# A change to a kernel

A Trainium2 kernel in raw Bass. Each change is traced through the code before it is run; then its result is given, and at the end why.

## The inputs

The reference program's inputs, by name, type and shape:

~~~text
x: float32 [3125, 256]
src: int32 [53125]
dst: int32 [53125]
edge_type_16: int32 [53125]
edge_weight: float32 [53125]
L0_gnn_thetas: float32 [3, 256, 256]
L0_gnn_phis: float32 [3, 256, 256]
L0_gnn_gammas: float32 [3, 256]
L0_gnn_betas: float32 [3, 256]
L1_gnn_basis1: float32 [8, 256, 256]
L1_gnn_att1: float32 [16, 8]
L1_gnn_root1: float32 [256, 256]
L1_gnn_bias1: float32 [256]
L1_gnn_ln1_g: float32 [256]
L1_gnn_ln1_b: float32 [256]
L1_gnn_basis2: float32 [8, 256, 256]
L1_gnn_att2: float32 [16, 8]
L1_gnn_root2: float32 [256, 256]
L1_gnn_bias2: float32 [256]
L1_gnn_ln2_g: float32 [256]
L1_gnn_ln2_b: float32 [256]
L2_gnn_W: float32 [256, 256]
L2_gnn_b: float32 [256]
L3_gnn_Wqkv: float32 [256, 768]
L3_gnn_bqkv: float32 [768]
L3_gnn_ln_attn_g: float32 [256]
L3_gnn_ln_attn_b: float32 [256]
L3_gnn_ln_res_g: float32 [256]
L3_gnn_ln_res_b: float32 [256]
L3_gnn_W_in: float32 [256, 1024]
L3_gnn_b_in: float32 [1024]
L3_gnn_W_out: float32 [1024, 256]
L3_gnn_b_out: float32 [256]
~~~

## The kernel

This version passes the check below. Parts that the changes do not touch are left out, as marked.

~~~python
import itertools
from contextlib import ExitStack, contextmanager
import numpy as np
import concourse.bass as bass
from concourse import mybir
from concourse.alu_op_type import AluOpType as ALU
FP32 = mybir.dt.float32
BF16 = mybir.dt.bfloat16
FP16 = mybir.dt.float16
I32 = mybir.dt.int32
ACT = mybir.ActivationFunctionType
AX = mybir.AxisListType
P = 128
N = 3125
D = 256
E = 53125
TILES = -(-N // P)
ROWS = TILES * P
LAST = N - (TILES - 1) * P
STEPS = -(-E // P // 8) * 8
SLOTS = P * STEPS
TAIL = E - (P - 1) * STEPS
GROUP = 8
GROUPS = STEPS // GROUP
RING = 4
LAYERS = 3
# ... lines 27 to 32 stand in the diff
EPS = 1e-5
NEG = -1e30
ROUND = 12582912.0
BLOCK_BITS = 7
NODE_BITS = 12
BITS = P // GROUP
PIECES = 4
PIECE = 12
APART = 1024.0
OTHER_MIDDLE = 2048.0
SERIAL = itertools.count()
def buffer(stack, nc, name, cols, dt=FP32):
    return stack.enter_context(nc.sbuf_tensor(f"{name}_{next(SERIAL)}", [P, cols], dt))
# ... lines 46 to 52 left out
def phase(nc, *names):
    with ExitStack() as stack:
        sems = [stack.enter_context(nc.semaphore(f"{n}_{next(SERIAL)}")) for n in names]
# ... lines 56 to 63 left out
def counted_steps(engine, sem):
    done = itertools.count(1)
    def then(instruction):
        instruction.then_inc(sem, 1)
        engine.wait_ge(sem, next(done))
    return then
def span(at, width):
    return slice(at, at + width)
def later(g):
    return not isinstance(g, int) or g >= 2
def bulk(ap, tiles=TILES):
    return ap.rearrange("p (a d) -> p a d", a=tiles)
def constants(nc, env):
    with ExitStack() as stack, phase(nc, "filled", "shaped", "grouped", "copied", "step", "turned") as \
            (filled, shaped, grouped, copied, step, turned), nc.Block() as block:
        own, bit, bits = buffer(stack, nc, "own", 1, I32), buffer(stack, nc, "bit", 1, I32), buffer(stack, nc, "bits", GROUP * BITS, BF16)
        @block.gpsimd
        def _(pool):
            pool.memset(env.ident[:], 0.0).then_inc(filled, 1)
# ... lines 83 to 108 left out
        def _(act):
            act.wait_ge(shaped, 3)
            nc.scalar.copy(env.ident16[:], env.ident[:]).then_inc(copied, 1)
# ... lines 112 to 155 left out
def edge_order(nc, env, order, target, given):
    col_a1, col_b = env.col_a1, env.col_b
    with ExitStack() as stack:
# ... lines 159 to 317 left out
        with ExitStack() as inner:
# ... lines 319 to 322 left out
            with phase(nc, *names) as (cut_high, cut, looked_up, picked, placed), \
                    nc.Block() as block:
                def part_of(g):
# ... lines 326 to 397 left out
        last, crosses = si("last", TILES), si("crosses", TILES)
# ... lines 399 to 431 left out
    body = RING * group
# ... lines 433 to 515 left out
        def sb(what, cols, dt=FP32):
# ... lines 517 to 520 left out
        self.last = sb("last", TILES, I32)
# ... lines 522 to 529 left out
    def spread_ends(self, nc, env, dram=None, nodes=()):
        order = self
# ... lines 532 to 577 left out
        self.inverse = buffer(stack, nc, f"{name}_inverse", TILES)
        self.root_inverse = buffer(stack, nc, f"{name}_root_inverse", TILES)
def shared(stack, nc):
    env = Env()
    def sb(name, cols, dt=FP32):
        return buffer(stack, nc, name, cols, dt)
    env.bank = [stack.enter_context(nc.psum_tensor(f"bank{i}", [P, 512], FP32)) for i in range(8)]
    env.ident, env.ident16, env.ones = sb("ident", P), sb("ident16", P, BF16), sb("ones", P)
    env.after, env.before = sb("after", P), sb("before", P)
    env.iota_p, env.iota_steps, env.own = sb("iota_p", P, BF16), sb("iota_steps", STEPS, FP16), sb("own", 1)
    env.iota_a1, env.inv_a1 = sb("iota_a1", TILES), sb("inv_a1", TILES)
    env.tmp = sb("tmp", STEPS)
    env.own_group, env.code, env.own_code = sb("own_group", GROUP * P, BF16), sb("code", P, BF16), sb("own_code", GROUP * P, BF16)
    env.six, env.ones16 = sb("six", 1), sb("ones16", 1, BF16)
    return env
def edge_buffers(stack, nc, env):
    env.col_a1, env.col_b = buffer(stack, nc, "col_a1", STEPS), buffer(stack, nc, "col_b", STEPS)
def edge_pass(nc, env, order, table, states, fold, tail, loads=(), prepare=None, spare=None, lent_rows=None, beside=None, mixing=None):
    with ExitStack() as stack:
        held_rows = 0 if lent_rows is None else min(RING, lent_rows[:].shape[1] // (GROUP * D))
        rows = [lent_rows[:, b * GROUP * D:(b + 1) * GROUP * D] for b in range(held_rows)] \
            + [buffer(stack, nc, "rows", GROUP * D) for _ in range(RING - held_rows)]
        lent = 0 if spare is None else min(RING, spare[:].shape[1] // (GROUP * D))
# ... lines 601 to 703 left out
def tile_at(values, a, tiles=1):
    return values[:, a * D:(a + tiles) * D]
class FinishRelational:
    def __init__(self, nc, order, own, bias, y, stats):
        self.nc, self.order, self.own, self.bias, self.y, self.stats = nc, order, own, bias, y, stats
    def prepare(self, then):
        then(self.nc.vector.tensor_tensor(out=bulk(self.own[:]), in0=bulk(self.own[:]), in1=over_tiles(self.bias[:]), op=ALU.add))
        then(self.nc.vector.tensor_tensor(out=self.own[:], in0=self.own[:], in1=self.y[:], op=ALU.add))
class FinishNormalised:
    def __init__(self, nc, order, own, bias, x, stats):
        self.nc, self.order, self.own, self.bias = nc, order, own, bias
    def prepare(self, then):
        then(self.nc.vector.tensor_tensor(out=bulk(self.own[:]), in0=bulk(self.own[:]), in1=over_row(self.order.root_inverse[:]), op=ALU.mult))
        then(self.nc.vector.tensor_tensor(out=bulk(self.own[:]), in0=bulk(self.own[:]), in1=over_tiles(self.bias[:]), op=ALU.add))
def over_tiles(row, tiles=TILES):
# ... lines 719 to 725 left out
def halves(w, cols):
    return w[:].rearrange("p (s o) -> p s o", s=2)
def by_halves(dram):
    return dram.rearrange("(s p) o -> p s o", p=P)
# ... lines 730 to 737 left out
        factor, offset = buffer(stack, nc, "factor", TILES), buffer(stack, nc, "offset", TILES)
        chunks = TILES // CHUNK
# ... lines 740 to 811 left out
    def __init__(self, big, at=0):
        self.big, self.at = big, at
    def take(self, cols, dt=FP32):
# ... lines 815 to 821 left out
        self.nc, self.env, self.order, self.big = nc, env, order, big
        lent = Lent(big[:])
        self.z, self.col_a, self.col_b = lent.take(STEPS * BITS, BF16), lent.take(STEPS), lent.take(STEPS)
        self.spot, self.lent = lent.take(STEPS), lent
        self.at = big[:, big[:].shape[1] - STEPS:]
# ... lines 827 to 836 left out
        lent = Lent(self.sort.big[:], self.sort.lent.at)
# ... lines 838 to 840 left out
        self.bits_made, self.hot, self.turned, self.copied, self.tallied, self.summed, self.totalled = sems
        nc, env, sort, order = self.sort.nc, self.sort.env, self.sort, self.sort.order
        bits_made, hot, turned, copied, tallied, summed, totalled = sems
# ... lines 844 to 846 left out
            def body(g, h):
                if later(g):
                    pe.wait_ge(copied, g - 1)
                nc.tensor.transpose(turn_bank[h][:, 0:P], sort.z[:, g * P:(g + 1) * P], env.ident16[:]).then_inc(turned, 1)
                pe.wait_ge(hot, 2 * g + 2)
                for u in range(GROUP):
                    last = nc.tensor.matmul(env.bank[2][:, 0:TILES], self.hot_b[h][:, u * P:(u + 1) * P], self.hot_a[h][:, u * TILES:(u + 1) * TILES],
                                            start=g == 0 and u == 0,
                                            stop=g == GROUPS - 1 and u == GROUP - 1)
                last.then_inc(tallied, 1)
# ... lines 857 to 863 left out
            def body(g, h):
                act.wait_ge(turned, g + 1)
                nc.scalar.copy(sort.z[:, g * P:(g + 1) * P], turn_bank[h][:, 0:P]).then_inc(copied, 1)
# ... lines 867 to 874 left out
        nc, sort, order, part = self.sort.nc, self.sort, self.sort.order, self.part
        then = counted_steps(dve, self.bits_made)
        then(nc.vector.tensor_single_scalar(part, order.node[:], BLOCK_BITS, op=ALU.logical_shift_right))
        then(nc.vector.tensor_scalar(out=sort.col_a, in0=part, scalar1=1.0, scalar2=None, op0=ALU.add))
# ... lines 879 to 885 left out
        then(nc.vector.tensor_tensor(out=order.row[:], in0=order.row[:], in1=part, op=ALU.bitwise_or))
    def group(self, dve, g, h):
        nc, env, sort = self.sort.nc, self.sort.env, self.sort
# ... lines 889 to 893 left out
        nc, env, order = self.sort.nc, self.sort.env, self.sort.order
# ... lines 895 to 911 left out
        def sb(name, cols, dt=FP32):
# ... lines 913 to 918 left out
        self.step, self.rooted, self.hot, self.used, self.opened, self.opened_row, self.masked_ends, self.summed, self.kept = sems
    def tensor(self, pe):
        nc, env = self.sort.nc, self.sort.env
# ... lines 922 to 935 left out
        nc, env, order = self.sort.nc, self.sort.env, self.sort.order
# ... lines 937 to 942 left out
        nc, env, order = self.sort.nc, self.sort.env, self.sort.order
        first, second, third, fourth = folds
        n_blk, n_stp, l_blk, l_stp, end, crosses = self.n_blk, self.n_stp, self.l_blk, self.l_stp, self.end, self.crosses
        then = counted_steps(dve, self.step)
# ... lines 947 to 951 left out
        then(nc.vector.tensor_scalar(out=order.inverse[:], in0=order.count[:], scalar1=1.0, scalar2=None, op0=ALU.add))
        then(nc.vector.reciprocal(order.inverse[:], order.inverse[:]))
        then(nc.vector.tensor_scalar(out=order.some[:], in0=order.count[:], scalar1=1.0, scalar2=None, op0=ALU.min))
# ... lines 955 to 962 left out
        then(nc.vector.tensor_tensor(out=end[:], in0=order.start[:], in1=order.count[:], op=ALU.add))
        then(nc.vector.tensor_scalar(out=end[:], in0=end[:], scalar1=-1.0, scalar2=0.0, op0=ALU.add, op1=ALU.max))
        locate(end, l_blk, l_stp)
        then(nc.vector.tensor_copy(order.last[:], end[:]))
        then(nc.vector.tensor_tensor(out=crosses[:], in0=l_blk[:], in1=n_blk[:], op=ALU.is_gt))
        then(nc.vector.tensor_tensor(out=crosses[:], in0=crosses[:], in1=order.some[:], op=ALU.mult))
        then(nc.vector.scalar_tensor_tensor(out=l_blk[:], in0=l_blk[:], scalar=1.0, in1=crosses[:], op0=ALU.add, op1=ALU.mult))
        then(nc.vector.tensor_scalar(out=order.end_block[:], in0=l_blk[:], scalar1=-1.0, scalar2=None, op0=ALU.add))
# ... lines 971 to 980 left out
        then(nc.vector.tensor_scalar(out=order.keep[:], in0=env.bank[0][:, 0:STEPS], scalar1=-1.0, scalar2=1.0, op0=ALU.mult, op1=ALU.add))
        then(nc.vector.tensor_reduce(out=self.open_all[:], in_=order.keep[:], axis=AX.X, op=ALU.min))
# ... lines 983 to 1053 left out
            def body(g, h):
                compare(g, h)
                tally(g, h)
                rank(g, h)
                look_up(g, h)
# ... lines 1059 to 1063 left out
            def body(g, h):
                for s in range(2):
                    act.wait_ge(self.code_met, 2 * g + s + 1)
                    if s == 0 and later(g):
                        act.wait_ge(self.tallied, g - 1)
                    nc.scalar.activation(self.hot_b[h][:, s * half:(s + 1) * half], self.code_bank[s][:, 0:half], ACT.Relu,
                                         bias=env.six[:, 0:1]).then_inc(self.hot_block, 1)
                for s in range(2):
                    act.wait_ge(self.crossed, 2 * g + s + 1)
                    if s == 0 and later(g):
                        act.wait_ge(self.looked_up, g - 1)
                    nc.scalar.activation(self.hot_r[h][:, s * half:(s + 1) * half], self.code_bank[s][:, 0:half], ACT.Relu,
                                         bias=env.six[:, 0:1]).then_inc(self.hot_row, 1)
                act.wait_ge(self.added, g + 1)
                if later(g):
                    act.wait_ge(self.looked_up, g - 1)
                nc.scalar.copy(bulk(self.high_low[h][:], GROUP)[:, :, 0:TILES], bulk(self.part[h][:], GROUP)).then_inc(self.cut_high, 1)
# ... lines 1081 to 1141 left out
class MoveTargets:
# ... lines 1143 to 1160 left out
            def body(g, h):
                pe.wait_ge(self.hot, g + 1)
                for u in range(GROUP):
                    pe.wait_ge(self.marked, g * GROUP + u + 1)
                    for i in range(PIECES):
                        last = nc.tensor.matmul(env.bank[i][:, 0:STEPS], self.marks[h][i][:, u * P:(u + 1) * P],
                                                self.hot_step[h][:, u * STEPS:(u + 1) * STEPS],
                                                start=g == 0 and u == 0,
                                                stop=g == GROUPS - 1 and u == GROUP - 1)
                last.then_inc(self.used, 1)
# ... lines 1171 to 1173 left out
            def body(g, h):
                act.wait_ge(self.block_made, g + 1)
                for u in range(GROUP):
                    for i in range(1, PIECES):
                        last = nc.scalar.activation(self.marks[h][i][:, u * P:(u + 1) * P], self.hot_block[h][:, u * P:(u + 1) * P], ACT.Copy,
                                                    scale=self.pieces[i][:, g * GROUP + u:g * GROUP + u + 1])
                    last.then_inc(self.marked, 1)
# ... lines 1181 to 1223 left out
    PREPARED = 4 + 2 + 6 + 3 + 2
    def behind(self, dve):
# ... lines 1226 to 1229 left out
        done = itertools.count(MoveTargets.PREPARED + 1)
# ... lines 1231 to 1246 left out
BLOCK = 4
# ... lines 1248 to 1250 left out
def block_of(turned, s, b):
    at = s * ROWS + b * BLOCK * P
# ... lines 1253 to 1258 left out
def load_relative(sp, loaded, weights, theta, phi):
    of = weights[:].rearrange("p (s o) -> p s o", s=2)
    sp.dma_start(of[:, :, 0:D], by_halves(theta)).then_inc(loaded, 16)
    sp.dma_start(of[:, :, D:], by_halves(phi)).then_inc(loaded, 16)
def first_rows(nc, env, x, turned, staged, weights, theta, phi, floor, states, table, sort):
    banks = 4
    of = weights[:].rearrange("p (s o) -> p s o", s=2)
# ... lines 1266 to 1312 left out
def relative_turn(nc, env, order, states, tail, best, turned, agg, weights, gain, shift, after, table=None, x=None, stats=None, given_x=None):
    picks = 4
    row = order.shut_row
    with ExitStack() as stack:
# ... lines 1317 to 1323 left out
        with phase(nc, *names) as sems, nc.Block() as block:
            tail_turned, cleared, scanned, back, carried, marked, picked, joined, summed, bent, counted, \
                step, variance, rooted, ready, made, filled, kept, stored, blanked, loaded = sems[:21]
# ... lines 1327 to 1338 left out
            def _(pe):
                def own_part(b):
                    if b >= 2:
                        pe.wait_ge(bent, 2 * (b - 1))
                    for s in range(2):
                        for k in range(2):
                            at = (2 * k + 1) * D + s * P
# ... lines 1346 to 1351 left out
                def add_best(a):
                    b, at = a // BLOCK, a % BLOCK
                    final = at == BLOCK - 1 or a == TILES - 1
# ... lines 1355 to 1392 left out
            def _(act):
# ... lines 1394 to 1398 left out
                nc.scalar.activation(factor[:], factor[:], ACT.Sqrt).then_inc(rooted, 1)
# ... lines 1400 to 1405 left out
            def _(dve):
# ... lines 1407 to 1424 left out
                for a in range(TILES):
# ... lines 1426 to 1428 left out
                    nc.vector.scalar_tensor_tensor(out=tile_at(best, a), in0=pick_bank(a), scalar=order.stays[:, a:a + 1],
                                                   in1=tile_at(best, a), op0=ALU.add, op1=ALU.max).then_inc(joined, 1)
# ... lines 1431 to 1440 left out
                dve.wait_ge(rooted, 1)
# ... lines 1442 to 1464 left out
            def _(sp):
# ... lines 1466 to 1472 left out
                for a in range(TILES):
                    sp.wait_ge(kept, a + 1)
                    sp.dma_start(table[a * P:(a + 1) * P, :], tile_at(best, a)).then_inc(stored, 16)
                sp.wait_ge(stored, 16 * TILES)
def relative_block(nc, env, order, target, given_x, edges, x, best, turned, agg, theta_dram, phi_dram, gains, shifts, table, states, layers=LAYERS):
    with ExitStack() as stack:
        weights = [buffer(stack, nc, "weights", 2 * 2 * D) for _ in range(2)]
# ... lines 1480 to 1484 left out
        first_rows(nc, env, x, turned, best, weights[0], theta_dram[0], phi_dram[0], floor, states, table, sort)
        for layer in range(layers):
            final = layer == layers - 1
            now, after = weights[layer % 2], None if final else weights[(layer + 1) % 2]
            loads = [(gain[:], gains[layer]), (shift[:], shifts[layer])]
            prepare = None
            if not final:
                of = after[:].rearrange("p (s o) -> p s o", s=2)
                loads += [(of[:, :, 0:D], by_halves(theta_dram[layer + 1])), (of[:, :, D:], by_halves(phi_dram[layer + 1]))]
                def prepare(then, of=of):
                    then(nc.vector.tensor_tensor(out=of[:, :, D:], in0=of[:, :, D:], in1=of[:, :, 0:D], op=ALU.subtract))
            edge_pass(nc, env, order, table, states[0:SLOTS, :], "max", tail, loads, prepare=prepare, spare=agg, lent_rows=best,
# ... lines 1497 to 1630 stand in the diff
    shares = (6, 5, 5)
    def __init__(self, nc, basis_dram, att_dram, table):
        self.nc, self.basis_dram, self.att_dram, self.table = nc, basis_dram, att_dram, table
    def room(self, stack):
        self.basis, self.att = buffer(stack, self.nc, "basis", BASES * 2 * D), buffer(stack, self.nc, "att", TYPES * BASES)
        self.weights = buffer(stack, self.nc, "mixture", 4 * D)
    def take(self, sems):
        self.basis_loaded, self.mixed, self.filed = sems
    def load(self, sp):
        sp.dma_start(self.att[:], spread(self.att_dram.rearrange("r b -> (r b)"))).then_inc(self.basis_loaded, 16)
        sp.dma_start(self.basis[:].rearrange("p (b s o) -> p b s o", b=BASES, s=2), self.basis_dram.rearrange("b (s p) o -> p b s o", p=P)
                     ).then_inc(self.basis_loaded, 16)
    def file(self, sp, c):
        sp.wait_ge(self.mixed, (c + 1) * (2 * BASES))
        sp.dma_start(self.table[:, c * (4 * D):(c + 1) * (4 * D)], self.weights[:]).then_inc(self.filed, 16)
    def group(self, dve, c, h):
# ... lines 1647 to 1649 left out
        first = c == 0
        if h == 0:
            if first:
# ... lines 1653 to 1655 left out
        for k in range(sum(self.shares[:h]), sum(self.shares[:h + 1])):
            b, r = k // 2, k % 2
            w_r = self.weights[:].rearrange("p (s o) -> p s o", s=2)[:, :, r * D:(r + 1) * D]
            basis_b = self.basis[:, b * 2 * D:(b + 1) * 2 * D].rearrange("p (s o) -> p s o", s=2)
            factor = self.att[:, c * (2 * BASES) + r * BASES + b:c * (2 * BASES) + r * BASES + b + 1]
            if b == 0:
                nc.vector.tensor_scalar(out=w_r, in0=basis_b, scalar1=factor, scalar2=None, op0=ALU.mult).then_inc(self.mixed, 1)
            else:
                dve.wait_ge(self.mixed, c * (2 * BASES) + k - 1)
                nc.vector.scalar_tensor_tensor(out=w_r, in0=basis_b, scalar=factor, in1=w_r,
                                               op0=ALU.mult, op1=ALU.add).then_inc(self.mixed, 1)
def typed_turn(nc, env, order, states, tail, out, own, y, stats, gain, shift, mixture, root_dram, table):
    pair, banks, parts = 2 * D, 5, TYPES // 2
    chunks = [(0, 1), (1, 5), (5, 10), (10, 15), (15, 20), (20, 25)]
    ahead = 5
    chunk_of = {a: c for c, (lo, hi) in enumerate(chunks) for a in range(lo, hi)}
    marks = 4
    with ExitStack() as stack:
        prefix, carry = buffer(stack, nc, "prefix", 2 * (P + 1)), buffer(stack, nc, "carry", D)
        hot = [buffer(stack, nc, "hot", P) for _ in range(marks)]
        weights, root = buffer(stack, nc, "weights", TYPES * 2 * D), buffer(stack, nc, "root", 2 * D)
        staged = [buffer(stack, nc, "staged", pair) for _ in range(parts)]
        turned_y = [buffer(stack, nc, "turned_y", D) for _ in range(2)]
# ... lines 1679 to 1683 left out
        with phase(nc, *names) as sems, nc.Block() as block:
            (loaded, lifted, cleared, scanned, back, carried, marked, picked, joined, added, rated, step, variance, rooted, ready, normed,
             shaped, bent, turned, copied, filled, read_act, read_dve, scaled, root_made, kept) = sems[:26]
            gathered, stored = sems[26:26 + len(chunks)], sems[26 + len(chunks):]
            root_bank, turn_bank, pick_bank = (env.bank[b][:, 0:D] for b in range(banks, banks + 3))
            def wait_read(engine, m):
                engine.wait_ge((read_act, read_dve)[m % 2], m // 2 + 1)
# ... lines 1691 to 1699 left out
            def _(sp):
                for c in range(parts):
                    sp.dma_start(weights[:, c * 4 * D:(c + 1) * 4 * D], mixture[:, c * 4 * D:(c + 1) * 4 * D]).then_inc(loaded, 16)
                sp.dma_start(halves(root, D), by_halves(root_dram)).then_inc(loaded, 16)
                rows_of = table.rearrange("(a p r) o -> a p (r o)", p=P, r=TYPES)
                for a in range(TILES):
                    for c in range(parts):
                        wait_read(sp, a * parts + c)
                        sp.dma_start(rows_of[a][:, c * pair:(c + 1) * pair], staged[c][:]).then_inc(stored[c], 16)
                for c in range(parts):
                    sp.wait_ge(stored[c], 16 * TILES)
            @block.tensor
            def _(pe):
                def pick(a):
                    pe.wait_ge(marked, a + 1)
                    if a >= 1:
                        pe.wait_ge(joined, a)
# ... lines 1717 to 1724 left out
                def multiply(a, c):
                    m = a * parts + c
                    if m >= banks:
                        wait_read(pe, m - banks)
# ... lines 1729 to 1761 left out
            def copy_out(engine, copy, read, m):
                engine.wait_ge(filled, m + 1)
                if m >= parts:
                    engine.wait_ge(stored[m % parts], m // parts * 16)
                copy(staged[m % parts][:], products(m)).then_inc(read, 1)
# ... lines 1767 to 1894 left out
def normal_turn(nc, env, order, states, tail, out, own, x, y, stats, gain, shift, w_dram, table):
# ... lines 1896 to 1903 left out
    with ExitStack() as stack:
        prefix, carry = buffer(stack, nc, "prefix", 2 * (P + 1)), buffer(stack, nc, "carry", D)
        hot = [buffer(stack, nc, "hot", P) for _ in range(marks)]
        weights = buffer(stack, nc, "weights", 2 * D)
# ... lines 1908 to 1912 left out
        with phase(nc, *names) as sems, nc.Block() as block:
# ... lines 1914 to 1922 left out
            def rows(tensor, c):
# ... lines 1924 to 1939 left out
            def _(pe):
# ... lines 1941 to 1969 left out
                done = 0
                for t in range(count + 2):
                    if t < count:
                        for a in itertools.islice(picks, chunks[t][1] - done):
                            pick(a)
                        done = chunks[t][1]
# ... lines 1976 to 1989 left out
            def _(act):
# ... lines 1991 to 2002 left out
                def keep_turned(a):
# ... lines 2004 to 2006 left out
                    nc.scalar.copy(turned_x[a % 2][:], turn_bank(a)).then_inc(copied, 1)
# ... lines 2008 to 2031 left out
            def _(dve):
# ... lines 2033 to 2039 left out
                def join(c):
                    lo, hi = chunks[c]
                    dve.wait_ge(gathered[c], 16 * (hi - lo))
                    for a in range(lo, hi):
                        dve.wait_ge(picked, a + 1)
                        nc.vector.scalar_tensor_tensor(out=tile_at(out, a), in0=tile_at(out, a), scalar=order.some[:, a:a + 1],
                                                       in1=pick_bank(a), op0=ALU.mult, op1=ALU.add).then_inc(joined, 1)
                        if a + marks < TILES:
                            mark(a + marks)
                    for a in range(lo, hi):
                        dve.wait_ge(joined, a + 1)
# ... lines 2051 to 2062 left out
                def factor_of(c, done):
                    lo, hi = chunks[c]
                    dve.wait_ge(rooted, done)
# ... lines 2066 to 2068 left out
                def shape(c):
                    lo, hi = chunks[c]
                    part = bulk(rows(y, c), hi - lo)
# ... lines 2072 to 2074 left out
                def add_rows(c):
                    dve.wait_ge(bent, c + 1)
                    then(nc.vector.tensor_tensor(out=rows(y, c), in0=rows(y, c), in1=rows(x, c), op=ALU.add))
# ... lines 2078 to 2089 left out
                    if t < count:
                        join(t)
                        spread_of(t, out)
                    if t >= 1:
                        shape(t - 1)
                    if t < count:
                        factor_of(t, first_norm(t))
                    if t >= 1:
                        add_rows(t - 1)
                        spread_of(t - 1, y)
                        factor_of(t - 1, second_norm(t - 1))
def relational_layers(nc, env, order, x, y, out, own, given, mixture, table, states, w_dram, next_table):
    def of(n, *which):
# ... lines 2103 to 2109 stand in the diff
        stats = buffer(stack, nc, "stats", TILES * 6)
        def loads(n):
            return [(tile[:], spread(dram)) for tile, dram in zip((bias, gain, shift), vectors(n))]
        edge_pass(nc, env, order, table, states, "weighted", tail, loads(1), prepare=FinishRelational(nc, order, own, bias, x, stats).prepare,
                  spare=out, lent_rows=y, mixing=Mixture(nc, *of(2, "basis", "att"), mixture))
        typed_turn(nc, env, order, states, tail, out, own, y, stats, gain[:], shift[:], mixture, *of(2, "root"), table)
        finish = FinishRelational(nc, order, own, bias, y, stats)
        edge_pass(nc, env, order, table, states, "weighted", tail, loads(2), prepare=finish.prepare, spare=out)
        normal_turn(nc, env, order, states, tail, out, own, x, y, stats, gain[:], shift[:], w_dram, next_table)
def normalised_layer(nc, env, order, x, out, own, bias_dram, table, states, spare, steps, given, qv_table, k_rows):
    with ExitStack() as stack:
        bias, tail = buffer(stack, nc, "bias", D), buffer(stack, nc, "tail", D)
# ... lines 2122 to 2124 left out
        wide = 3 * D
        held = buffer(stack, nc, "qkv_weights", 2 * wide), buffer(stack, nc, "qkv_bias", wide), buffer(stack, nc, "gain", 2), buffer(stack, nc, "shift", 2)
        loads = [(bias[:], spread(bias_dram)), (held[2][:], gain_dram), (held[3][:], shift_dram)]
        for at, of in ((0, 0), (1, 2), (2, 1)):
            cols = slice(of * D, (of + 1) * D)
            loads += [(halves(held[0], wide)[:, :, at * D:(at + 1) * D], by_halves(w_dram)[:, :, cols]),
                      (held[1][:, at * D:(at + 1) * D], spread(b_dram[cols]))]
        edge_pass(nc, env, order, table, states, "sum", tail, loads, prepare=finish.prepare, spare=spare, beside=steps)
        attention_turn(nc, env, order, states, tail, out, own, x, spare, stats, steps, held, qv_table, k_rows)
PAIR = 2 * D
ROW = D + 2 * HEADS
FEW = 8
GROUPS_T = STEPS // FEW
WINDOW_ROWS = ROWS + P
MANY = 3
class StepOrder:
    lead = 0
    names = ("ready", "filed", "loaded0", "loaded1", "turned", "made", "marked", "summed", "settled", "kept")
    def __init__(self, stack, nc, env, by_source, by_target, flat, window_table, k_rows):
# ... lines 2144 to 2147 left out
        self.first = env.tmp
# ... lines 2149 to 2159 left out
    def share(self, block, sems):
# ... lines 2161 to 2163 left out
        loaded, rows, whole, rest = (loaded0, loaded1), self.rows, MANY * P, STEPS - MANY * P
# ... lines 2165 to 2183 left out
        def _(pe):
            for a in range(2):
# ... lines 2186 to 2188 left out
                nc.tensor.transpose(env.bank[a][:, whole:STEPS], rows[a][0:rest, whole:whole + P], env.ident[0:rest, 0:rest]).then_inc(turned, 1)
# ... lines 2190 to 2197 left out
            nc.tensor.matmul(env.bank[5][:, 0:STEPS], shifted[:, 1:], self.first[:], start=True, stop=True).then_inc(summed, 1)
# ... lines 2199 to 2206 left out
    def ahead(self, dve):
# ... lines 2208 to 2265 left out
def attention_turn(nc, env, order, states, tail, out, own, x, y, stats, steps, held, qv_table, k_rows):
    weights, bias, gain, shift = held
    scale = float(D) ** -0.5
    wide, marks = 3 * D, 6
# ... lines 2270 to 2272 left out
    with ExitStack() as stack:
# ... lines 2274 to 2278 left out
        turned_y, staged_qv, staged_k = ([buffer(stack, nc, name, cols) for _ in range(2)] for name, cols in
# ... lines 2280 to 2283 left out
        with phase(nc, *names) as sems, nc.Block() as block:
# ... lines 2285 to 2296 left out
            def rows(tensor, c):
# ... lines 2298 to 2319 left out
            def _(pe):
# ... lines 2321 to 2363 left out
                done = 2
                for t in range(count + 2):
                    if t < count:
                        for a in itertools.islice(picks, chunks[t][1] - done):
                            pick(a)
                        done = chunks[t][1]
# ... lines 2370 to 2985 left out
                def then(instruction):
                    instruction.then_inc(step, 1)
                    dve.wait_ge(step, next(count))
# ... lines 2989 to 3129 left out
def kernel(**inputs):
# ... lines 3131 to 3136 left out
    for name in NAMES:
# ... lines 3138 to 3148 left out
        given[name] = nc.dram_tensor(f"in_{name}", a.shape, _mybir.dt.from_np(a.dtype), kind="ExternalInput").ap()
# ... lines 3150 to 3153 left out
~~~

## The check

Each version is built for the chip and then run in the instruction-level simulator with its race detector on. The run must end, and the outputs must be finite and agree with the reference within bounds. A version can fail by a data race, a semaphore race, a deadlock, NaN or inf, wrong values, a read of memory that it has not written, or a refusal by the build. The simulator fills memory that was never written with NaN and refuses most reads of bytes that still belong to an earlier tile.

## Change 1, to the kernel above

~~~diff
--- before.py
+++ after.py
@@ -27,6 +27,12 @@
 CHUNK = 5
 TYPES = 16
 BASES = 8
+PART = P // BASES
+PARTS = D // PART
+PAIRS = PARTS // 2
+FRONT = 2
+FRONTS = -(-TILES // FRONT)
+ARRANGED = 7
 HEADS = 8
 DH = D // HEADS
 DFF = 4 * D
@@ -1497,134 +1503,150 @@
                       beside=companions[layer])
             relative_turn(nc, env, order, states, tail, best, turned, agg, now, gain, shift, after, table, x, stats, given_x)
         row_norm(nc, best, x, stats=stats)
-def typed_rows(nc, env, y, turned_y, own, inverse, basis_dram, att_dram, root_dram, table):
-    pair, banks, slots = 2 * D, 5, 10
-    chunks = TYPES // 2
-    reads = TILES
+def typed_rows(nc, env, y, turned_y, own, inverse, basis_dram, att_dram, root_dram, table, spare):
+    wide = FRONT * P
     with ExitStack() as stack:
         basis, att = buffer(stack, nc, "basis", BASES * 2 * D), buffer(stack, nc, "att", TYPES * BASES)
-        weights = [buffer(stack, nc, "weights", 2 * pair) for _ in range(2)]
-        root = buffer(stack, nc, "root", 2 * D)
-        staged = [buffer(stack, nc, "staged", pair) for _ in range(slots)]
-        names = ["loaded", "root_loaded", "turned", "copied", "mixed", "filled", "read_act", "read_dve", "scaled",
-                 "rooted", "joined"] + [f"stored{s}" for s in range(slots)]
+        lent = PARTS * wide
+        root, mixer = spare[:, lent:lent + 2 * D], spare[:, lent + 2 * D:lent + 2 * D + TYPES * PART]
+        base_of, part_of, chosen = buffer(stack, nc, "base_of", BASES), buffer(stack, nc, "part_of", PART), buffer(stack, nc, "chosen", TYPES * BASES)
+        share = buffer(stack, nc, "share", TYPES)
+        fronts = [spare[:, 0:lent], buffer(stack, nc, "fronts", lent)]
+        staged = [buffer(stack, nc, "staged", TYPES * D) for _ in range(2)]
+        names = ["loaded", "root_loaded", "arranged", "turned", "copied", "fronted", "front_act", "front_dve", "filled", "read_act", "read_dve",
+                 "scaled", "rooted", "joined", "stored0", "stored1"]
         with phase(nc, *names) as sems, nc.Block() as block:
-            loaded, root_loaded, turned, copied, mixed, filled, read_act, read_dve, scaled, rooted, joined = sems[:11]
-            stored = sems[11:]
-            last_pair = chunks // 2 - 1
-            def first(i):
-                return isinstance(i, int) and i == 0
-            def over_pairs(engine, body):
-                body(0)
-                for i in range(1, last_pair):
-                    body(i)
-                body(last_pair)
-            def wait_read(engine, i, m):
-                if m >= 0:
-                    engine.wait_ge((read_act, read_dve)[m % 2], i * reads + m // 2 + 1)
+            loaded, root_loaded, arranged, turned, copied, fronted, front_act, front_dve = sems[:8]
+            filled, read_act, read_dve, scaled, rooted, joined = sems[8:14]
+            stored = sems[14:]
+            raw = staged[0]
+            def tiles_of(k):
+                return min(FRONT, TILES - k * FRONT)
+            def over_parts(front, mix):
+                for k in range(FRONTS):
+                    for q in range(PAIRS):
+                        front(k, q)
+                        if k:
+                            for j in (2 * q, 2 * q + 1):
+                                mix((k - 1) * FRONT + j // PAIRS, j % PAIRS)
+                for j in range(PAIRS * tiles_of(FRONTS - 1)):
+                    mix((FRONTS - 1) * FRONT + j // PAIRS, j % PAIRS)
             @block.sync
             def _(sp):
+                sp.dma_start(raw[:].rearrange("p (b s o) -> p b s o", b=BASES, s=2), basis_dram.rearrange("b (s p) o -> p b s o", p=P)).then_inc(loaded, 16)
                 sp.dma_start(att[:], spread(att_dram.rearrange("r b -> (r b)"))).then_inc(loaded, 16)
-                sp.dma_start(basis[:].rearrange("p (b s o) -> p b s o", b=BASES, s=2), basis_dram.rearrange("b (s p) o -> p b s o", p=P)).then_inc(loaded, 16)
-                sp.dma_start(halves(root, D), by_halves(root_dram)).then_inc(root_loaded, 16)
+                sp.dma_start(root.rearrange("p (s o) -> p s o", s=2), by_halves(root_dram)).then_inc(root_loaded, 16)
                 rows_of = table.rearrange("(a p r) o -> a p (r o)", p=P, r=TYPES)
-                def body(i):
-                    for h in range(2):
-                        for a in range(TILES):
-                            m = h * TILES + a
-                            wait_read(sp, i, m)
-                            sp.dma_start(rows_of[a][:, span((2 * i + h) * pair, pair)], staged[m % slots][:]).then_inc(stored[m % slots], 16)
-                for i in range(0, chunks // 2):
-                    body(i)
-                for s in range(slots):
-                    sp.wait_ge(stored[s], 16 * (chunks * TILES // slots))
+                for a in range(TILES):
+                    sp.wait_ge(read_act, (a + 1) * (PAIRS // 2))
+                    sp.wait_ge(read_dve, (a + 1) * (PAIRS // 2))
+                    sp.dma_start(rows_of[a], staged[a % 2][:]).then_inc(stored[a % 2], 16)
+                sp.wait_ge(stored[0], 16 * ((TILES + 1) // 2))
+                sp.wait_ge(stored[1], 16 * (TILES // 2))
                 sp.wait_ge(root_loaded, 16)
             @block.tensor
             def _(pe):
                 for a in range(TILES):
-                    if a >= banks:
-                        pe.wait_ge(copied, a - banks + 1)
+                    if a >= 5:
+                        pe.wait_ge(copied, a - 4)
                     for s in range(2):
-                        last = nc.tensor.transpose(env.bank[a % banks][:, s * P:(s + 1) * P], y[:, a * D + s * P:a * D + (s + 1) * P], env.ident[:])
+                        last = nc.tensor.transpose(env.bank[3 + a % 5][:, s * P:(s + 1) * P], y[:, a * D + s * P:a * D + (s + 1) * P], env.ident[:])
                     last.then_inc(turned, 1)
                 pe.wait_ge(copied, TILES)
+                pe.wait_ge(arranged, ARRANGED)
                 pe.wait_ge(root_loaded, 16)
-                def body(i):
-                    final = isinstance(i, int) and i == last_pair
-                    for h in range(2):
-                        pe.wait_ge(mixed, (2 * i + h + 1) * (2 * BASES))
-                        for a in range(TILES):
-                            m = h * TILES + a
-                            bank = env.bank[a % banks]
-                            if m >= banks:
-                                wait_read(pe, i, m - banks)
-                            elif not first(i):
-                                wait_read(pe, i - 1, m - banks + 2 * TILES)
-                            if final and h == 1 and a >= banks:
-                                pe.wait_ge(scaled, a - banks + 1)
-                            for s in range(2):
-                                last = nc.tensor.matmul(bank[:, 0:pair], turned_y[:, a * D + s * P:a * D + (s + 1) * P],
-                                                        weights[h][:, s * pair:(s + 1) * pair], start=s == 0, stop=s == 1)
-                            last.then_inc(filled, 1)
-                            if final and h == 1:
-                                if a >= 2:
-                                    pe.wait_ge(joined, a - 1)
-                                for s in range(2):
-                                    last = nc.tensor.matmul(env.bank[banks + a % 2][:, 0:D], turned_y[:, a * D + s * P:a * D + (s + 1) * P],
-                                                            root[:, s * D:(s + 1) * D], start=s == 0, stop=s == 1)
-                                last.then_inc(rooted, 1)
-                over_pairs(pe, body)
-            def copy_out(engine, copy, read, i, h, a):
-                m = h * TILES + a
-                engine.wait_ge(filled, i * (2 * TILES) + m + 1)
-                if m >= slots or not first(i):
-                    engine.wait_ge(stored[m % slots], (i * (2 * TILES // slots) + m // slots) * 16)
-                copy(staged[m % slots][:], env.bank[a % banks][:, 0:pair]).then_inc(read, 1)
+                def front(k, q):
+                    f, tiles = k * PAIRS + q, tiles_of(k)
+                    if f >= 3:
+                        pe.wait_ge((front_act, front_dve)[(f - 3) % 2], (f - 3) // 2 + 1)
+                    for j in range(2):
+                        for s in range(2):
+                            at = (s * PARTS + 2 * q + j) * P
+                            last = nc.tensor.matmul(
+                                env.bank[f % 3][:, j * wide:j * wide + tiles * P], basis[:, at:at + P],
+                                bulk(tile_at(turned_y, k * FRONT, tiles), tiles)[:, :, s * P:(s + 1) * P], start=s == 0, stop=s == 1)
+                    last.then_inc(fronted, 1)
+                def mix(a, q):
+                    k, m = a // FRONT, a * PAIRS + q
+                    if a % FRONT == 0:
+                        pe.wait_ge((front_act, front_dve)[q % 2], (k * PAIRS + q) // 2 + 1)
+                    if m >= 4:
+                        pe.wait_ge((read_dve, read_act)[m % 2], (m - 4) // 2 + 1)
+                    for j in range(2):
+                        at = (2 * q + j) * wide + a % FRONT * P
+                        last = nc.tensor.matmul(env.bank[3 + m % 4][:, j * D:(j + 1) * D], fronts[k % 2][:, at:at + P], mixer, start=True, stop=True)
+                    last.then_inc(filled, 1)
+                    if q == PAIRS - 1:
+                        if a >= 2:
+                            pe.wait_ge(joined, a - 1)
+                        for s in range(2):
+                            last = nc.tensor.matmul(env.bank[7][:, a % 2 * D:(a % 2 + 1) * D], turned_y[:, a * D + s * P:a * D + (s + 1) * P],
+                                                    root[:, s * D:(s + 1) * D], start=s == 0, stop=s == 1)
+                        last.then_inc(rooted, 1)
+                over_parts(front, mix)
+            def keep_front(engine, copy, done, k, q):
+                f, cols = k * PAIRS + q, tiles_of(k) * P
+                engine.wait_ge(fronted, f + 1)
+                if k >= 2 and q < 2:
+                    engine.wait_ge(filled, (k - 1) * (FRONT * PAIRS))
+                copy(bulk(fronts[k % 2][:, 2 * q * wide:2 * (q + 1) * wide], 2)[:, :, 0:cols], bulk(env.bank[f % 3][:, 0:2 * wide], 2)[:, :, 0:cols]
+                     ).then_inc(done, 1)
+            def keep_rows(engine, copy, done, a, q):
+                m = a * PAIRS + q
+                engine.wait_ge(filled, m + 1)
+                if a >= 2 and q < 2:
+                    engine.wait_ge(stored[a % 2], 16 * (a // 2))
+                    engine.wait_ge(scaled, a - 1)
+                rows = staged[a % 2][:].rearrange("p (r q j o) -> p r q j o", r=TYPES, q=PAIRS, j=2)[:, :, q, :, :]
+                copy(rows, env.bank[3 + m % 4][:].rearrange("p (j r o) -> p r j o", j=2, r=TYPES)).then_inc(done, 1)
             @block.scalar
             def _(act):
                 for a in range(TILES):
                     act.wait_ge(turned, a + 1)
-                    nc.scalar.copy(tile_at(turned_y, a), env.bank[a % banks][:, 0:D]).then_inc(copied, 1)
-                def body(i):
-                    for m in range(0, 2 * TILES, 2):
-                        copy_out(act, nc.scalar.copy, read_act, i, m // TILES, m % TILES)
-                over_pairs(act, body)
+                    nc.scalar.copy(tile_at(turned_y, a), env.bank[3 + a % 5][:, 0:D]).then_inc(copied, 1)
+                act.wait_ge(arranged, ARRANGED)
+                def front(k, q):
+                    if q % 2 == 0:
+                        keep_front(act, nc.scalar.copy, front_act, k, q)
+                def mix(a, q):
+                    if q % 2:
+                        keep_rows(act, nc.scalar.copy, read_act, a, q)
+                over_parts(front, mix)
             @block.vector
             def _(dve):
-                def mix(c, h, k):
-                    b, r = k // 2, k % 2
-                    if k == 0 and (not isinstance(c, int) or c >= 2):
-                        dve.wait_ge(filled, (c - 1) * TILES)
-                    w_r = weights[h][:].rearrange("p (s o) -> p s o", s=2)[:, :, r * D:(r + 1) * D]
-                    basis_b = basis[:, b * 2 * D:(b + 1) * 2 * D].rearrange("p (s o) -> p s o", s=2)
-                    factor = att[:, span(c * (2 * BASES) + r * BASES + b, 1)]
-                    if b == 0:
-                        nc.vector.tensor_scalar(out=w_r, in0=basis_b, scalar1=factor, scalar2=None, op0=ALU.mult).then_inc(mixed, 1)
-                    else:
-                        dve.wait_ge(mixed, c * (2 * BASES) + k - 1)
-                        nc.vector.scalar_tensor_tensor(out=w_r, in0=basis_b, scalar=factor, in1=w_r,
-                                                       op0=ALU.mult, op1=ALU.add).then_inc(mixed, 1)
-                def body(i):
-                    final = isinstance(i, int) and i == last_pair
-                    for h in range(2):
-                        ahead = iter(range(0 if final and h == 1 else 2 * BASES))
-                        for a in range(TILES):
-                            if (h * TILES + a) % 2:
-                                copy_out(dve, nc.vector.tensor_copy, read_dve, i, h, a)
-                                for k in itertools.islice(ahead, 2):
-                                    mix(2 * i + h + 1, 1 - h, k)
-                            if final and h == 1:
-                                wait_read(dve, i, TILES + a)
-                                nc.vector.tensor_scalar(out=tile_at(own, a), in0=env.bank[a % banks][:, D:pair], scalar1=inverse[:, a:a + 1],
-                                                        scalar2=None, op0=ALU.mult).then_inc(scaled, 1)
-                                dve.wait_ge(rooted, a + 1)
-                                dve.wait_ge(scaled, a + 1)
-                                nc.vector.tensor_tensor(out=tile_at(own, a), in0=tile_at(own, a), in1=env.bank[banks + a % 2][:, 0:D],
-                                                        op=ALU.add).then_inc(joined, 1)
+                def own_rows(a):
+                    dve.wait_ge(read_act, (a + 1) * (PAIRS // 2))
+                    dve.wait_ge(read_dve, (a + 1) * (PAIRS // 2))
+                    nc.vector.tensor_scalar(out=tile_at(own, a), in0=staged[a % 2][:, (TYPES - 1) * D:], scalar1=inverse[:, a:a + 1],
+                                            scalar2=None, op0=ALU.mult).then_inc(scaled, 1)
+                    dve.wait_ge(rooted, a + 1)
+                    dve.wait_ge(scaled, a + 1)
+                    nc.vector.tensor_tensor(out=tile_at(own, a), in0=tile_at(own, a), in1=env.bank[7][:, a % 2 * D:(a % 2 + 1) * D],
+                                            op=ALU.add).then_inc(joined, 1)
+                def front(k, q):
+                    if q % 2:
+                        keep_front(dve, nc.vector.tensor_copy, front_dve, k, q)
+                def mix(a, q):
+                    if q % 2 == 0:
+                        keep_rows(dve, nc.vector.tensor_copy, read_dve, a, q)
+                    if a and q == 3:
+                        own_rows(a - 1)
+                then = counted_steps(dve, arranged)
+                then(nc.vector.tensor_reduce(out=base_of[:], in_=env.ident[:].rearrange("p (b o) -> p b o", b=BASES), axis=AX.X, op=ALU.add))
+                then(nc.vector.tensor_reduce(out=part_of[:], in_=env.ident[:].rearrange("p (b o) -> p o b", b=BASES), axis=AX.X, op=ALU.add))
                 dve.wait_ge(loaded, 32)
-                for k in range(2 * BASES):
-                    mix(0, 0, k)
-                over_pairs(dve, body)
+                by_type = chosen[:].rearrange("p (r b) -> p r b", r=TYPES)
+                then(nc.vector.tensor_tensor(out=by_type, in0=att[:].rearrange("p (r b) -> p r b", r=TYPES),
+                                             in1=base_of[:].unsqueeze(1).broadcast_to([P, TYPES, BASES]), op=ALU.mult))
+                then(nc.vector.tensor_reduce(out=share[:], in_=by_type, axis=AX.X, op=ALU.add))
+                then(nc.vector.tensor_tensor(out=mixer.rearrange("p (r o) -> p r o", r=TYPES), in0=share[:].unsqueeze(2).broadcast_to([P, TYPES, PART]),
+                                             in1=part_of[:].unsqueeze(1).broadcast_to([P, TYPES, PART]), op=ALU.mult))
+                for s in range(2):
+                    then(nc.vector.tensor_copy(
+                        basis[:, s * PARTS * P:(s + 1) * PARTS * P].rearrange("p (g b o) -> p g b o", g=PARTS, b=BASES),
+                        raw[:].rearrange("p (b s g o) -> p s g b o", b=BASES, s=2, g=PARTS)[:, s]))
+                over_parts(front, mix)
+                own_rows(TILES - 1)
 class Mixture:
     names = ("basis_loaded", "mixed", "filed")
     rounds = TYPES // 2
@@ -2103,7 +2125,7 @@
         return [given[f"L1_gnn_{w}{n}"] for w in which]
     def vectors(n):
         return [given[name] for name in (f"L1_gnn_bias{n}", f"L1_gnn_ln{n}_g", f"L1_gnn_ln{n}_b")]
-    typed_rows(nc, env, x, out, own, order.inverse, *of(1, "basis", "att", "root"), table)
+    typed_rows(nc, env, x, out, own, order.inverse, *of(1, "basis", "att", "root"), table, y)
     with ExitStack() as stack:
         tail = buffer(stack, nc, "tail", D)
         bias, gain, shift = (buffer(stack, nc, n, D) for n in ("bias", "gain", "shift"))
~~~

### Trace

1. The diff, hunk by hunk.
- Constants: PART=16, PARTS=16, PAIRS=8, FRONT=2, FRONTS=13, ARRANGED=7; TILES=25, wide=256.
- `typed_rows` head: new argument `spare`; `root`, `mixer`, `fronts[0]` lie in `spare`; new buffers `base_of`, `part_of`, `chosen`, `share`, `fronts[1]`, two `staged` of 4096 columns; `raw = staged[0]`.
- SP: basis into `raw`, one store per tile.
- PE: transposes into banks 3..7, `front` into banks 0..2, `mix` into banks 3..6, root products into the two halves of bank 7.
- ACT and DVE: `keep_front`, `keep_rows`, `own_rows`, seven `arranged` steps.
- Call: inside `typed_rows`, `y` is the caller's `x`, `turned_y` is `out`, `spare` is the caller's `y`.

2. Space. Per partition the old set held basis 16384 B, weights 8192, root 2048, staged 20480, att 512: 47616 B. The new set holds basis 16384, att 512, `fronts[1]` 16384, staged 32768, small buffers 640: 66688 B. The outer allocations are left out, so no total can be formed. In `spare`, lent = 4096, root takes 4096..4607 and mixer 4608..4863. `self.own[:]` is added to `self.y[:]` whole, which points to 25·256 = 6400 columns, so the three views fit and are disjoint.

3. Setup. The `then` calls number 2+1+1+1+2 = 7, equal to ARRANGED. `dve.wait_ge(loaded, 32)` is the full count of both loads and precedes the reads of `att` and `raw`. Can `raw` be overwritten early? ACT holds `act.wait_ge(arranged, ARRANGED)` before any `keep_rows`, and DVE waits on each step itself. PE reads `basis`, `mixer` and `root` only after `arranged` 7 and `root_loaded` 16.

4. Values. `base_of[p,b]` is 1 for p//16 = b and `part_of[p,o]` is 1 for p%16 = o. So `share[p,r] = att[r,p//16]` and `mixer[(b,o'),(r,o)] = att[r,b]·δ(o',o)`. `basis` is laid out (s,g,b,o), and `at = (s*PARTS+2q+j)*P` selects g = 2q+j. The front output has partitions (b,o') and nodes as columns. The mix output is [node,(r,o)] at column j·256. `keep_rows` puts it at r·256+q·32+j·16+o = r·256+g·16+o, the (r o) row of `table`. `staged[..][:, (TYPES-1)*D:]` is type 15, the same as the old `[:, D:pair]` of the last chunk. The arithmetic agrees.

5. Transposes. `pe.wait_ge(copied, a - 4)` at a=5 asks for copy 0 out of bank 3, the bank being reused. `pe.wait_ge(copied, TILES)` clears banks 3..7 before any later write.

6. Front banks. f=3 reuses bank 0; (f-3)%2 = 0 gives `front_act` ≥ 1, the copy of f=0. f=4 gives `front_dve` ≥ 1, the copy of f=1. f=103 gives `front_act` ≥ 51, the copy of f=100; both use bank 1. The groups j=0 and j=1 run one after the other, each closed before the next `start`. At k=12, tiles=1, and both the matmul and the copy use 128 columns per j; mix(24,q) reads `at..at+128`, which were written.

7. `fronts` buffers. mix(a,q) for even a waits on the copy of f = 8k+q: a=2, q=3 gives `front_dve` ≥ 6, and f=11 is DVE's sixth copy. Odd a follows all eight such waits on PE. Overwrite: `filled ≥ (k-1)*16`; k=2 gives 16, all mixes of tiles 0 and 1, issued in round k=1, so no cycle forms. Later q follow on the same engine behind that wait.

8. Mix banks and `staged`. m=4 gives `read_dve` ≥ 1, the copy of m=0 by DVE from bank 3; m=5 gives `read_act` ≥ 1. For a=2, `stored[0] ≥ 16` and `scaled ≥ 1` cover the store and `own_rows` read of tile 0, and q=0 (DVE) and q=1 (ACT) both carry them. `own_rows(0)` is issued at DVE's mix(1,3), ahead of keep_rows(2,0). A store on `stored[a%2]` needs `read_*` counts that follow the earlier store's 16, so one DMA is in flight per semaphore. Final waits 16·13 and 16·12 match 13 and 12 stores.

9. Cycles around `own_rows`. PE at mix(a,7) waits `joined ≥ a-1`, from `own_rows(a-2)` at DVE's mix(a-1,3), which needs only `rooted ≥ a-1` and copies of tile a-2. All were issued earlier. No deadlock.

10. Bank 7. PE writes `env.bank[7][:, a % 2 * D:(a % 2 + 1) * D]` and DVE reads `in1=env.bank[7][:, a % 2 * D:...]`, all 128 partitions each. The passing code used `env.bank[banks + a % 2]`, two banks, for which `joined ≥ a-1` sufficed. Is root(a) on PE ordered after the DVE read in `own_rows(a-1)`, which reads the other half of the same bank? The explicit wait `pe.wait_ge(joined, a - 1)` covers only `own_rows(a-2)`, and a=1 has none.

11. An indirect order for a=1. DVE's sequence in the second half of round k=1 (q=4 to 7) is keep_rows(1,0), keep_front(1,5), keep_rows(1,2), `own_rows(0)`, keep_rows(1,4), keep_front(1,7), keep_rows(1,6). PE's sequence there is front(1,4), mix(1,0..1), front(1,5), mix(1,2..3), front(1,6), mix(1,4..5), front(1,7), mix(1,6), mix(1,7), root(1). The last DVE waits on PE are these. mix(1,6), m=14, waits `read_dve ≥ 6`, the copy of m=10, keep_rows(1,2). front(1,7), f=15, waits `front_act`. front(1,6), f=14, waits `front_dve ≥ 6`, f=11. mix(1,7), m=15, waits `read_act ≥ 6`, keep_rows(1,3) on ACT, which waits only on `filled`. Every DVE instruction named precedes `own_rows(0)`. Nothing links the add of `own_rows(0)` to root(1).

12. The reverse order is missing too: the add waits `rooted ≥ 1`, not 2. So the PE write to columns 256..511 and the DVE read of columns 0..255 are unordered. PE has slack of m=14 and m=15 once keep_rows(1,2) ends, while DVE still runs the multiply and the add, so overlap is open in time as well. The Trainium skill, PSUM — Partial Sum Buffer, states that a TensorE write and a VectorE read on one bank and quadrant collide even at disjoint columns, and that the guard must be by bank, not address. For even a, say a=2, mix(2,6) waits on keep_rows(2,2), again just before `own_rows(1)`; front(2,3), f=19, waits `front_act`. The gap recurs for every tile.

13. Remaining operands. Each matmul output is at most 256 fp32 columns inside one bank. The add takes one PSUM input. ACT and DVE copy from different mix banks (m odd, m even) and never from the same f.

14. Weighing. Counts, layouts and SBUF reuse close in steps 3 to 9. The space growth of about 19 KiB could be refused at build, but the printed lines do not show it. The unordered pair on bank 7 holds in the program's wait structure on every schedule and is first met at root(1) against `own_rows(0)`. The forecast is a PSUM bank conflict reported as a data race; the doubt is whether the detector tracks this bank by address only, where the two halves are disjoint.

Verdict before the run: it fails with a data race (chance of passing: 17 in 100).

### Result

The version failed with a data race.

~~~text
PsumBankConflict: PSUM bank conflict (core 0): PE WRITE(bank7) and the earlier DVE READ(bank7) both use PSUM bank 7, partitions 0-31, and nothing orders them: the earlier instruction is DVE instruction #4254 and engine PE is only synchronized with DVE instructions through #4252.
Prior Instruction I-27623 : DVE TensorTensor wait:S[scaled_401]>=1 out=[dt.float32@own_133_set:[[6400, 128], [1, 256]]] in=[dt.float32@own_133_set:[[6400, 128], [1, 256]], dt.float32@bank7_set:[[512, 128], [1, 256]]] op=AluOpType.add  update:S[joined_403]++1
Current Instruction I-26002 :  PE Matmult out=[dt.float32@bank7_set+256:[[512, 128], [1, 256]]] in=[dt.float32@y_125_set+4096:[[6400, 128], [1, 256]], dt.float32@out_of_132_set+256:[[6400, 128], [1, 128]]] start_tensor_calc=True stop_tensor_calc=False tile_size=(128, 128) tile_position=(0, 0) 
~~~

## Trying a fix

Steps 10 to 12 found it. The prior I-27623, which updates `joined_403`, adds tile 0 from `bank7` columns 0 to 255. The current I-26002, reading `out_of_132_set+256`, is root(1) at `bank7_set+256`. With both halves of bank 7 kept, one repair is to make root(a) wait for `own_rows(a-1)`, hence `joined` ≥ a from a=1.

~~~diff
--- before.py
+++ after.py
@@ -1578,6 +1578,6 @@
                     last.then_inc(filled, 1)
                     if q == PAIRS - 1:
-                        if a >= 2:
-                            pe.wait_ge(joined, a - 1)
+                        if a >= 1:
+                            pe.wait_ge(joined, a)
                         for s in range(2):
                             last = nc.tensor.matmul(env.bank[7][:, a % 2 * D:(a % 2 + 1) * D], turned_y[:, a * D + s * P:a * D + (s + 1) * P],
~~~

Each root product now follows the previous add, so the TensorE write and the VectorE read never share bank 7 at once. The new risk is a cycle. DVE issues `own_rows(a-1)` at mix(a,3), and it needs only `rooted` ≥ a and work that PE issued before mix(a,7), so none forms, tile 24 included. No space or count changes. The front and mix banks already wait for their last reader; a later fault in left-out code remains possible. Chance of passing: 88 in 100.

The patched version passed the check.

The run confirms the repair under the simulator (not run on a chip). Waiting for `joined` ≥ a cures the fault with no more order than one shared bank needs, and both halves of bank 7 stay in use. It gives up the overlap of root(a) with the add of tile a-1. No other printed place shows the slip.

## Why change 1 failed

The rule is in the Trainium skill, PSUM — Partial Sum Buffer: two engines on one bank and quadrant collide even at disjoint columns, so the guard goes by bank. Before the change, alternating between two banks let a wait that reached back two tiles suffice. On a chip, an overlap would raise `PSUM_COLLISION` and give the reader wrong data by that page (not run).

The trace in hindsight. The forecast was right, and steps 10 to 12 decided it. Two numbers in step 2 are false: the small buffers hold 8+16+128+16 = 168 columns, 672 B and not 640, so the new set is 66720 B and not 66688; the growth of about 19 KiB and the verdict do not change. The result settles both doubts of step 14: the version was built, so space held, and the detector reports a conflict by bank and partition group although the columns are disjoint. Step 2 inferred the 6400 columns of `spare` without the allocation printed; the message confirms them with `y_125_set+4096` and row 6400, where `root` starts. The patched version passed, which bears out that the order on bank 7 was what the failing version lacked.

To carry over. When a change packs two alternating PSUM buffers into column halves of one bank, on the same 32-partition quadrants, check that every TensorE write to either half is ordered against another engine's access to the other half. A wait sized for two banks, reaching back two tiles, no longer suffices by itself.
